# A change to a kernel

A Trainium2 kernel in raw Bass. Each change is traced through the code before it is run; then its result is given, and at the end why.

## The inputs

From the reference program:

~~~python
kernel_name = 'mk_xattn_ffn_d2_seqx_r8_b34d01'
~~~

The reference program's inputs, by name, type and shape:

~~~text
x: float32 [2, 512, 128]
ctx_1024: float32 [2, 77, 128]
L0_xattn_conv_w: float32 [4, 128, 128]
L0_xattn_conv_b: float32 [128]
L0_ffn_router_w: float32 [8, 128]
L0_ffn_router_b: float32 [8]
L0_ffn_W: float32 [8, 128, 256]
L0_ffn_V: float32 [8, 128, 256]
L0_ffn_W_out: float32 [8, 256, 128]
L1_xattn_Wq: float32 [128, 128]
L1_xattn_bq: float32 [128]
L1_xattn_Wk: float32 [128, 128]
L1_xattn_bk: float32 [128]
L1_xattn_Wv: float32 [128, 128]
L1_xattn_bv: float32 [128]
L1_xattn_Wo: float32 [128, 128]
L1_xattn_bo: float32 [128]
L1_ffn_router_w: float32 [160, 128]
L1_ffn_expert_bias: float32 [160]
L1_ffn_w_gate: float32 [160, 64, 128]
L1_ffn_w_down: float32 [160, 128, 64]
L1_ffn_w_gate_shared: float32 [64, 128]
L1_ffn_w_down_shared: float32 [128, 64]
~~~

## The kernel

This version passes the check below. Parts that the changes do not touch are left out, as marked.

~~~python
import concourse.bass as bass
from concourse import mybir
from contextlib import ExitStack
F32 = mybir.dt.float32
F32R = mybir.dt.float32r
BF16 = mybir.dt.bfloat16
ALU = mybir.AluOpType
ACT = mybir.ActivationFunctionType
AX = mybir.AxisListType
P = 128
B, T, C = 2, 512, 77
NT = B * T // P
HALF = 512
EPS = 1e-5
UNITS, RATE = 256, 4
NCONV = (C - RATE) // RATE + 1
CONV_ROWS = NCONV * RATE
E0, HID0, CAPACITY = 8, 256, 256
H, D = 16, 8
GROUPS, HG = 4, 4
STACK = 3 * HG * D
SCALE = D ** -0.5
E1, INTER, TOP, ROUTED_SCALE = 160, 64, 8, 2.5
UNITS0 = 2 * E0
# ... lines 25 to 29 left out
ROW_GROUPS, KT = 4, 4
# ... lines 31 to 52 left out
NSPLIT = _at
# ... lines 54 to 56 left out
RB0, BV, BO, EB = 0, E0, E0 + P, E0 + 2 * P
NROWS = E0 + 2 * P + E1
def build_program(nc, x, ctx, conv_w, conv_b, split_in, consts_in, rows_in, bqk_in, w0_in, sel0_in, w1_in, sel1_in, gate_dram,
                  out):
    stack = ExitStack()
    with stack:
        def sb(name, shape, dt=F32):
            return stack.enter_context(nc.sbuf_tensor(name, shape, dt))
        def sem(name):
            return stack.enter_context(nc.semaphore(name))
        resid = sb("resid", [P, NT, P])
# ... lines 68 to 79 left out
        par_hi = sb("par_hi", [P, NSPLIT], F32R)
# ... lines 81 to 83 left out
        rows = sb("rows", [P, NROWS])
# ... lines 85 to 100 left out
        NE = 8
        gate1 = sb("gate1", [P, 4, NT, E1])
        key1, prob1, rest1 = (gate1[:, i, :, :] for i in range(3))
        last1 = gate1[:, 3, :, :].rearrange("p n e -> p (n e)")
# ... lines 105 to 115 left out
        k3 = sb("k3", [STACK, GROUPS, B, C])
        k3_part = sb("k3_part", [STACK, GROUPS, B, C], F32R)
        stacks = sb("stacks", [P, GROUPS * NT * P + B * H * C], F32R)
        q_stack = stacks[:, 0:GROUPS * NT * P].rearrange("p (g t) -> p g t", g=GROUPS)
        k_stack = stacks[:, GROUPS * NT * P:GROUPS * NT * P + B * H * C].rearrange("p (b h c) -> p b h c", b=B, h=H)
# ... lines 121 to 129 stand in the diff
        prob_parts1 = turned[:, :].bitcast(BF16)[:, 0:3 * NT * BLOCK]\
            .rearrange("p (n g j e) -> p n g j e", n=NT, j=3, e=EC)
        spread = (turned[:, :], more_room[:, :], gate1[:, 2:4, :, :].rearrange("p a n e -> p (a n e)")[:, 0:4 * HALF])
        oT = sb("oT", [P, NT * P])
# ... lines 134 to 146 left out
        down_hi = chunks[2 * NUP:2 * NUP + NDOWN - 1] + [par_hi[:, NT * P:NT * P + HALF]]
# ... lines 148 to 153 left out
        waiting0 = [gated[:, :, :].rearrange(flat3), oT[:, :], silu_more[:, 0, :], silu_more[:, 1, :]]
# ... lines 155 to 158 left out
        h1_hi = [stacks[:, 2 * i * NT * P:(2 * i + 1) * NT * P] for i in range(NH1 - 1)] + [par_hi[:, 0:NT * P]]
        h1_lo = [stacks[:, (2 * i + 1) * NT * P:(2 * i + 2) * NT * P] for i in range(NH1 - 1)] + [par_lo[:, 0:NT * P]]
        shared_h = oT
        q_full = (gated[:, 0, :], gated[:, 1, :], hw[:, 0, :], hw[:, 1, :])
        yT = shifted[:, 0:NT, :].rearrange("p n d -> p (n d)")
        xT = yT
        psum = stack.enter_context(nc.psum_tensor("psum", [P, 8, HALF], F32))
        bank = [psum[:, i, :] for i in range(8)]
        acc = bank[6:8]
        def hi(name, a=0, b=None):
            s, e = SPLIT[name]
            return par_hi[:, s + a:(e if b is None else s + b)]
        def lo(name, a=0, b=None):
            s, e = SPLIT[name]
            return par_lo[:, s + a:(e if b is None else s + b)]
        def full(name):
            return par[:, slice(*SPLIT[name])]
# ... lines 176 to 182 stand in the diff
        conv_loaded = sem("conv_loaded")
        par_loaded = sem("par_loaded")
        par_late_loaded = sem("par_late_loaded")
# ... lines 186 to 191 left out
        dve_step = sem("dve_step")
        pool_step = sem("pool_step")
        var_ready = sem("var_ready")
        std_ready = sem("std_ready")
        xn_ready = sem("xn_ready")
        xT_psum = sem("xT_psum")
# ... lines 198 to 219 left out
        q_lo_ready = sem("q_lo_ready")
        q1_psum = sem("q1_psum")
        q1_hi_ready = sem("q1_hi_ready")
# ... lines 223 to 228 stand in the diff
        q_max_ready = [sem(f"q_max_ready{b}") for b in range(B)]
        scoresT_ready = sem("scoresT_ready")
        exp_done = sem("exp_done")
# ... lines 232 to 237 left out
        proj_done = sem("proj_done")
# ... lines 239 to 278 left out
        y_psum = sem("y_psum")
# ... lines 280 to 290 left out
        l0_silu = sem("l0_silu")
# ... lines 292 to 296 left out
        def unit0(u):
            if u < UNITS0 - 4:
                return divmod(u, 2)
            half, e = divmod(u - (UNITS0 - 4), 2)
            return E0 - 2 + e, half
        def by_part(a):
            return a.rearrange("p (i q) -> p i q", i=2)
# ... lines 304 to 314 stand in the diff
            return a[:, t0:t1, 0:BLOCK].rearrange("p n (g e) -> p n g e", e=EC)
        def period_gates(w):
            r, half, _ = pairs_of(w)
# ... lines 318 to 326 left out
        def pairs_of(w):
            r, i = divmod(w, PER1)
            half, first = divmod(i, 2)
            return r, half, 2 * first
        def load_shifted(eng, b):
# ... lines 332 to 336 left out
            for i, (dst, t, p0, p1, row) in enumerate(pieces):
                if i == 2:
                    eng.wait_ge(rows_zeroed, 2)
                eng.dma_start(dst[p0:p1, t, :], x[b, row:row + p1 - p0, :]).then_inc(shift_loaded, 16)
        block = stack.enter_context(nc.Block())
        @block.sync
        def _(sp):
# ... lines 344 to 347 left out
            sp.wait_ge(zeroed, 1)
            for b in range(B):
                sp.dma_start(addend[UNITS - NCONV - P:P, b * (NT // B) + 1, :],
                             conv_b.unsqueeze(0).broadcast_to([NCONV, P])).then_inc(add_loaded, 16)
                sp.dma_start(addend[T - C - 3 * P:P, b * (NT // B) + 3, :], ctx[b, :, :]).then_inc(add_loaded, 16)
# ... lines 353 to 365 left out
            def spread_gates(r, half):
# ... lines 367 to 375 left out
                for i in range(2):
                    src = rows_of[r % KT - 1, r // KT, i, :, half * HALF:(half + 1) * HALF]
                    sp.dma_start(spread[slot][i * INTER:(i + 1) * INTER, :].rearrange("p (g t) -> p g t", g=ROW_GROUPS),
                                 src.unsqueeze(0).broadcast_to([INTER, ROW_GROUPS, HALF])).then_inc(l1_spread[slot], 16)
# ... lines 380 to 393 left out
            for i, (t0, t1) in enumerate(((0, NT // 2), (NT // 2, NT // 2 + 2), (NT // 2 + 2, NT))):
                sp.wait_ge(out_ready, i + 1)
                sp.dma_start(out.rearrange("b t d -> (b t) d").rearrange("(n p) d -> p n d", p=P)[:, t0:t1, :],
                             resid[:, t0:t1, :]).then_inc(stored, 16)
            sp.wait_ge(stored, 48)
        @block.gpsimd
        def _(pool):
            steps = [0]
            def step(ins):
                steps[0] += 1
                ins.then_inc(pool_step, 1)
                pool.wait_ge(pool_step, steps[0])
            pool.memset(shifted[:, 0:NT, :].rearrange("p (n two) d -> p n two d", two=2)[:, :, 1, :], 0.0)\
                .then_inc(rows_zeroed, 1)
# ... lines 408 to 415 stand in the diff
                    .then_inc(par_lo_ready, 1)
            pool.wait_ge(par_loaded, 16)
            pool.wait_ge(par_hi_ready, 1)
            par_low(0, NEARLY)
            pool.wait_ge(const_loaded, 16)
            pool.tensor_copy(ident_bf[:, :], ident).then_inc(ident_cast, 1)
            pool.tensor_copy(tri_bf[:, :], const[:, TRI:TRI + E0 * E0]).then_inc(ident_cast, 1)
            def split_part(high, low, full, width, done, count):
                pool.tensor_tensor(high, full, const[:, ONES:ONES + 1].broadcast_to([P, width]), ALU.mult)\
                    .then_inc(done, 1)
                pool.wait_ge(done, count + 1)
                pool.tensor_tensor(low, full, high.bitcast(F32), ALU.subtract).then_inc(done, 1)
                pool.wait_ge(done, count + 2)
            def split0_up(r):
                up = slice(0, 2 * HID0)
                pool.wait_ge(l0_loaded[r % 2], 16 * (r // 2 + 1))
                wait(pool, l0_a, 2 * (r - 1))
                split_part(w_hi[r % 2][:, up], w_lo[r % 2][:, up], raw[r % 2][:, up], 2 * HID0, l0_up_split, 2 * r)
            def split0_down(r):
                down = slice(2 * HID0, 3 * HID0)
                wait(pool, l0_down, 2 * (r - 1))
                split_part(w_hi[r % 2][:, down], w_lo[r % 2][:, down], raw[r % 2][:, down], HID0, l0_down_split, 2 * r)
            def split1(r):
                pool.wait_ge(l1_loaded[r % 2], 16 * (r // 2 + 1))
                if r == 0:
                    pool.wait_ge(l0_down, UNITS0)
# ... lines 442 to 448 left out
            def low_weights1(r):
# ... lines 450 to 453 left out
                pool.tensor_tensor(down_lo[r % NDOWN], raw[r % 2][:, HALF:2 * HALF], down_hi[r % NDOWN].bitcast(F32),
                                   ALU.subtract).then_inc(l1_down_split, 2)
            def keys_low():
                low = slice(2 * HG * D, STACK)
                pool.wait_ge(k3_ready, 2 * GROUPS)
                pool.tensor_tensor(k3_part[low, :, :, :], k3[low, :, :, :], k3_part[low, :, :, :].bitcast(F32),
                                   ALU.subtract).then_inc(k3_parted, 1)
# ... lines 461 to 466 left out
            def queries1_low():
                mid = slice(HG * D, 2 * HG * D)
                for g in range(GROUPS):
                    pool.wait_ge(q1_hi_ready, g + 1)
                    pool.wait_ge(q1_full_ready, g + 1)
                    dst = q_stack[mid, g, T:2 * T]
                    pool.tensor_tensor(dst, q_full[g][mid, :], dst.bitcast(F32), ALU.subtract).then_inc(q1_lo_ready, 1)
            def rows_low():
                for half in range(2):
                    cols = slice(half * HALF, (half + 1) * HALF)
                    pool.wait_ge(xT_hi_ready, 4 + half + 1)
                    pool.tensor_tensor(xT_lo[:, cols], xT[:, cols], xT_hi[:, cols].bitcast(F32), ALU.subtract)\
                        .then_inc(xT_lo_ready, 1)
            def gate_rests():
                def rest(k):
                    t0, t1 = GATE_SETS[k]
                    pool.wait_ge(prob_hi_ready, k + 1)
                    pool.tensor_tensor(by_cell(rest1, t0, t1), by_cell(prob1, t0, t1), prob_parts1[:, t0:t1, :, 0, :],
                                       ALU.subtract).then_inc(rest_ready, 1)
                def low(k):
# ... lines 487 to 489 left out
                    pool.tensor_tensor(prob_parts1[:, t0:t1, :, 2, :], by_cell(rest1, t0, t1),
                                       prob_parts1[:, t0:t1, :, 1, :], ALU.subtract).then_inc(prob_low_ready, 1)
                last = len(GATE_SETS) - 1
                rest(0)
                for k in range(1, last + 1):
# ... lines 495 to 501 stand in the diff
            pool.wait_ge(chosen_ready, 1)
            split0_down(0)
            split0_down(1)
# ... lines 505 to 508 left out
            for r in range(2, E0):
                split0_up(r)
                split0_down(r)
# ... lines 512 to 518 stand in the diff
            for r in range(2, NUP):
                split1(r)
            rows_low()
# ... lines 522 to 525 left out
        def _(act):
            def ln_std(n, t0, t1):
                act.wait_ge(var_ready, n)
# ... lines 529 to 531 left out
            def high_half(n, half):
                act.wait_ge(xT_psum, 2 * (n - 1) + half + 1)
                act.activation(xT_hi[:, half * HALF:(half + 1) * HALF], bank[half], ACT.Copy).then_inc(xT_hi_ready, 1)
            def full_then_high(n, count):
                act.wait_ge(xT_psum, 2 * n - 1)
                act.activation(xT[:, 0:HALF], bank[0], ACT.Copy).then_inc(xT_ready[0], 1)
                for half in range(2):
                    act.wait_ge(xT_ready[half], count)
# ... lines 540 to 545 left out
            act.dma_start(rows[:, :], rows_in.broadcast_to([P, NROWS])).then_inc(rows_loaded, 16)
# ... lines 547 to 551 left out
            act.activation(par_hi[:, 0:NEARLY], par[:, 0:NEARLY], ACT.Copy).then_inc(par_hi_ready, 1)
# ... lines 553 to 559 left out
            act.activation(eb_hi[:, :], rows[0:1, EB:EB + E1], ACT.Copy).then_inc(eb_hi_ready, 1)
            act.wait_ge(par_late_loaded, 16)
            act.activation(par_hi[:, NEARLY:NSPLIT], par[:, NEARLY:NSPLIT], ACT.Copy).then_inc(par_hi_ready, 1)
            ln_std(2, 0, NT)
            full_then_high(1, 1)
            for g in range(GROUPS):
                act.wait_ge(k_psum, g // 2 * 2 + 2)
                for part, dst in ((slice(0, STACK), k3_part), (slice(2 * HG * D, STACK), k3)):
                    act.activation(dst[part, g, :, :], bank[2 + g // 2][part, (g % 2) * B * C:(g % 2 + 1) * B * C]
                                   .rearrange("p (b c) -> p b c", b=B),
                                   ACT.Identity, bias=bqk[part, GROUPS + g:GROUPS + g + 1]).then_inc(k3_ready, 1)
            act.preload_act_table(ACT.Silu)
            def silu0(u):
                act.wait_ge(l0_b, u + 1)
                wait(act, l0_gated, u - 1)
                act.activation(by_part(silu0_out[u % 2]), psum[:, 2:4, :], ACT.Silu).then_inc(l0_silu, 1)
            def high0(v):
                act.wait_ge(l0_hw, v + 1)
                wait(act, l0_down, v + 1 - NH0)
                act.activation(h0_hi[v % NH0], weighed0[v % 2], ACT.Copy).then_inc(l0_hi, 1)
            def stack_head(h):
                act.wait_ge(k3_parted, 1)
                act.activation(k_stack[0:STACK, :, h, :], k3_part[:, h // HG, :, :].bitcast(F32), ACT.Copy,
                               scale=const[0:STACK, HMASK + h % HG:HMASK + h % HG + 1]).then_inc(k_stack_ready, 1)
# ... lines 584 to 595 left out
            act.wait_ge(l0_down, UNITS0 - 2)
# ... lines 597 to 599 left out
            v = UNITS0 - 1
            for part in range(2):
                cols = slice(part * HALF, (part + 1) * HALF)
                act.wait_ge(l0_hw, v + part + 1)
                act.activation(h0_hi[v % NH0][:, cols], weighed0[v % 2][:, cols], ACT.Copy).then_inc(l0_hi, 1)
            high_half(2, 0)
            act.wait_ge(l0_down, UNITS0)
            act.activation(yT[:, HALF:2 * HALF], acc[1], ACT.Copy).then_inc(yT_ready[1], 1)
            for g in range(GROUPS):
                act.wait_ge(q_psum, g + 1)
                act.activation(q_stack[0:STACK, g, 0:T], bank[2 + g][0:STACK, :], ACT.Identity,
                               bias=bqk[:, g:g + 1]).then_inc(q_hi_ready, 1)
            def head_exp(i):
                act.wait_ge(scoresT_ready, i + 1)
                wait(act, pv_done, i // HG - 1)
                act.activation(exps[:, i % NE, :], bank[head_bank(i)][0:C, :], ACT.Exp, scale=SCALE).then_inc(exp_done, 1)
# ... lines 616 to 661 stand in the diff
            act.activation(oT[:, T:2 * T], bank[1], ACT.Copy).then_inc(oT_ready[1], 1)
            for half in range(2):
                ln_std_half(3, half)
# ... lines 665 to 742 left out
        def _(dve):
            steps = [0]
            def step(ins):
                steps[0] += 1
                ins.then_inc(dve_step, 1)
                dve.wait_ge(dve_step, steps[0])
# ... lines 749 to 763 left out
            def statistics_half(half):
                statistics(resid, range(half * NT // 2, (half + 1) * NT // 2)).then_inc(var_ready, 1)
# ... lines 766 to 768 left out
            def low_half(n, half):
                cols = slice(half * HALF, (half + 1) * HALF)
# ... lines 771 to 773 left out
            def conv_operand():
                dve.wait_ge(convT_psum, 1)
                dve.wait_ge(zeroed, 2)
                at = UNITS - NCONV - P
# ... lines 778 to 782 left out
            statistics(shifted, range(NT + B)).then_inc(var_ready, 1)
# ... lines 784 to 797 left out
            statistics(resid, with_conv).then_inc(var_ready, 1)
# ... lines 799 to 801 left out
            for half in range(2):
                cols = slice(half * HALF, (half + 1) * HALF)
# ... lines 804 to 812 left out
            def gate0(u, part=slice(0, 2)):
                n, cols = part.stop - part.start, slice(part.start * HALF, part.stop * HALF)
                dve.wait_ge(l0_silu, u + 1)
                dve.wait_ge(l0_a, u + 1)
                dve.tensor_tensor(waiting0[u % NWAIT0][:, cols].rearrange("p (i q) -> p i q", i=n),
                                  silu0_out[u % 2][:, cols].rearrange("p (i q) -> p i q", i=n), psum[:, part, :], ALU.mult)\
                    .then_inc(l0_gated, 1)
            def weigh0(v, part=slice(0, 2)):
                n, cols = part.stop - part.start, slice(part.start * HALF, part.stop * HALF)
                dve.wait_ge(l0_gated, v + part.stop if v == UNITS0 - 1 else v + 1)
                dve.wait_ge(l0_gates, v + 1)
                wait(dve, l0_hi, v - 1)
                wait(dve, l0_lo, v - 1)
                dve.tensor_tensor(weighed0[v % 2][:, cols].rearrange("p (i q) -> p i q", i=n),
                                  waiting0[v % NWAIT0][:, cols].rearrange("p (i q) -> p i q", i=n),
                                  bank[4 + v % 2].unsqueeze(1).broadcast_to([P, n, HALF]), ALU.mult).then_inc(l0_hw, 1)
            def low0(v, part=slice(0, 2)):
                cols = slice(part.start * HALF, part.stop * HALF)
                dve.wait_ge(l0_hi, v + part.start + 1)
                dve.tensor_tensor(h0_lo[v % NH0][:, cols], weighed0[v % 2][:, cols], h0_hi[v % NH0][:, cols].bitcast(F32),
                                  ALU.subtract).then_inc(l0_lo, 1)
            other = lg0_psum.unsqueeze(2).broadcast_to([P, NT, E0, E0])
            own = lg0[:, :, :].unsqueeze(3).broadcast_to([P, NT, E0, E0])
            dve.tensor_tensor(pair_gt[:, :, :, :], other, own, ALU.is_gt)
            step(dve.tensor_tensor(pair_eq[:, :, :, :], other, own, ALU.is_equal))
            flat = "p n a b -> p n (a b)"
            dve.wait_ge(ident_cast, 2)
            step(dve.tensor_tensor(pair_eq[:, :, :, :].rearrange(flat), pair_eq[:, :, :, :].rearrange(flat),
                                   tri_bf[:, :].unsqueeze(1).broadcast_to([P, NT, E0 * E0]), ALU.mult))
            step(dve.tensor_tensor(pair_gt[:, :, :, :], pair_gt[:, :, :, :], pair_eq[:, :, :, :], ALU.add))
            step(dve.tensor_reduce(rank0[:, :, :], pair_gt[:, :, :, :], AX.X, ALU.add))
            dve.tensor_scalar(chosen0[:, :, :], rank0[:, :, :], 2.0, None, ALU.is_lt).then_inc(chosen_ready, 1)
            dve.tensor_scalar(second0[:, :, :], rank0[:, :, :], 1.0, None, ALU.is_equal)
            dve.tensor_scalar(first0[:, :, :], rank0[:, :, :], 0.0, None, ALU.is_equal)
            step(dve.tensor_reduce(top0[:, 0, :], lg0[:, :, :], AX.X, ALU.max))
            step(dve.tensor_tensor(tmp0[:, :, :], lg0[:, :, :], second0[:, :, :], ALU.mult))
# ... lines 849 to 855 stand in the diff
                                  bank[4][0:C, b * P:(b + 1) * P].rearrange("p (h d) -> p h d", h=H),
                                  rows[0:C, BV:BV + P].rearrange("p (h d) -> p h d", h=H), ALU.add).then_inc(v_ready, 1)
            dve.wait_ge(tanh_ready, 1)
            dve.tensor_scalar(top0[:, 4, :], top0[:, 3, :], -0.5, 0.5, ALU.mult, ALU.add)
            step(dve.tensor_scalar(top0[:, 5, :], top0[:, 3, :], 0.5, 0.5, ALU.mult, ALU.add))
            dve.tensor_tensor(first0[:, :, :], first0[:, :, :],
                              top0[:, 4, :].unsqueeze(2).broadcast_to([P, NT, E0]), ALU.mult)
            step(dve.tensor_tensor(second0[:, :, :], second0[:, :, :],
                                   top0[:, 5, :].unsqueeze(2).broadcast_to([P, NT, E0]), ALU.mult))
            step(dve.tensor_tensor(comb0[:, :, :], first0[:, :, :], second0[:, :, :], ALU.add))
            gate0(0)
            dve.wait_ge(place_ready, 1)
            step(dve.scalar_tensor_tensor(comb0[:, :, :], bank[7][:, 0:NT * E0].rearrange("p (n e) -> p n e", n=NT),
                                          float(CAPACITY), comb0[:, :, :], ALU.is_lt, ALU.mult))
            rest = tmp0[:, :, :]
            step(dve.tensor_copy(parts0[:, :, 0, :], comb0[:, :, :]))
            step(dve.tensor_tensor(rest, comb0[:, :, :], parts0[:, :, 0, :], ALU.subtract))
            step(dve.tensor_copy(parts0[:, :, 1, :], rest))
            dve.tensor_tensor(parts0[:, :, 2, :], rest, parts0[:, :, 1, :], ALU.subtract).then_inc(parts0_ready, 1)
# ... lines 875 to 877 left out
            for u in range(2, UNITS0 - 1):
# ... lines 879 to 883 left out
            u = UNITS0 - 1
            parts = (slice(0, 1), slice(1, 2))
            weigh0(u - 1)
            for part in parts:
                gate0(u, part)
            low0(u - 1)
# ... lines 890 to 896 stand in the diff
                weigh0(u, part)
            normalise_half(2, 0)
            for part in parts:
                low0(u, part)
            low_half(2, 0)
            def query_low(g):
                mid = slice(HG * D, 2 * HG * D)
                dve.wait_ge(q_hi_ready, g + 1)
# ... lines 905 to 931 stand in the diff
                dve.wait_ge(pv_turned, n + 1)
                pv = bank[0].rearrange("p (t h d) -> p t h d", t=NT // B, h=HG)
                step(dve.reciprocal(inv[:, n % 2, :, :], pv[:, :, :, D]))
                dve.tensor_tensor(onat[:, t0:t0 + NT // B, g * HG * D:(g + 1) * HG * D].rearrange("p t (h d) -> p t h d", h=HG),
                                  pv[:, :, :, 0:D],
                                  inv[:, n % 2, :, :].unsqueeze(3).broadcast_to([P, NT // B, HG, D]), ALU.mult)\
                    .then_inc(onat_ready, 1)
            def copy_group(n):
# ... lines 940 to 986 stand in the diff
            add_half(1, 0, proj_done, 2)
            statistics_half(1)
            normalise_half(3, 1)
            dve.wait_ge(xT_psum, 6)
            dve.tensor_copy(xT[:, HALF:2 * HALF], bank[1]).then_inc(xT_ready[1], 1)
            def choose(k):
                t0, t1 = GATE_SETS[k]
# ... lines 994 to 1002 left out
                step(last)
                for t in range(t0, t1):
                    last = dve.match_replace(key1[:, t, :], best1[:, t, :], key1[:, t, :], -3e38)
                step(last)
                step(dve.tensor_scalar(mask1[:, t0:t1, :], key1[:, t0:t1, 0:BLOCK], -1e38, None, ALU.is_lt))
            def keep_chosen(k):
# ... lines 1009 to 1011 left out
                dve.tensor_tensor(parts1[:, t0:t1, :, 0:3 * EC].rearrange("p n c (j e) -> p (n c) j e", e=EC),
                                  prob_parts1[:, t0:t1, :, :, :].rearrange("p n g j e -> p (n g) j e"),
                                  mask1[:, t0:t1, :].rearrange("p n (g e) -> p (n g) e", e=EC).unsqueeze(2)
                                  .broadcast_to(shape), ALU.mult).then_inc(parts1_ready, 1)
# ... lines 1016 to 1029 left out
            def add_shared():
                dve.wait_ge(shared_down, 1)
                for half in range(2):
                    part = resid[:, half * NT // 2:(half + 1) * NT // 2, :]
# ... lines 1034 to 1073 left out
            def outputs(t0, t1, at):
                for t in range(t0, t1):
                    last = dve.scalar_tensor_tensor(resid[:, t, :], bank[at][:, (t % 4) * P:(t % 4 + 1) * P],
                                                    scale1[:, t:t + 1], resid[:, t, :], ALU.mult, ALU.add)
                last.then_inc(out_ready, 1)
            dve.wait_ge(shared_added, 1)
            dve.wait_ge(y_psum, 3)
            outputs(0, NT // 2, 0)
            dve.wait_ge(half_done, 2)
            for i in range(2):
                cols = slice(i * 2 * P, (i + 1) * 2 * P)
                dve.tensor_copy(yT[:, HALF:2 * HALF][:, cols], acc[1][:, cols]).then_inc(last_yT_ready, 1)
# ... lines 1086 to 1089 left out
        def _(pe):
            mm = nc.tensor.matmul
            def three(dst, w, rhs, start, stop):
                (wh, wl), (rh, rl) = w, rhs
# ... lines 1094 to 1102 stand in the diff
            def transpose_rows(before, t0=0, t1=NT):
                for t in range(t0, t1):
                    pe.wait_ge(xn_ready, before + t + 1)
                    last = nc.tensor.transpose(bank[t // 4][:, (t % 4) * P:(t % 4 + 1) * P], xn[:, t, :], ident)
                    if t % 4 == 3:
                        last.then_inc(xT_psum, 1)
            pe.wait_ge(const_loaded, 16)
            for b in range(B):
                pe.wait_ge(xn_ready, b + 1)
                last = nc.tensor.transpose(bank[0][:, b * P:(b + 1) * P], xn[:, NT + b, :], ident)
# ... lines 1113 to 1115 left out
            for b in range(B):
                for r in range(RATE):
                    last = mm(bank[1][:, b * P:(b + 1) * P], conv_x[:, b, r, :], conv_w_sb[:, r, :],
# ... lines 1119 to 1122 left out
            for g in range(GROUPS):
                c = (g * STACK, (g + 1) * STACK)
                three(bank[2 + g // 2][0:STACK, (g % 2) * B * C:(g % 2 + 1) * B * C],
                      (hi("wk", *c), lo("wk", *c)), (hi("ctxT"), lo("ctxT")), True, True).then_inc(k_psum, 1)
# ... lines 1127 to 1158 left out
            def b0(u):
# ... lines 1160 to 1162 left out
                wait(pe, l0_silu, u)
                ups0(u, HID0, 2, l0_b)
            def a0(u):
                pe.wait_ge(xT_lo_ready, 2)
                wait(pe, l0_gated, u)
                ups0(u, 0, 0, l0_a)
            def gates0(v):
# ... lines 1170 to 1174 left out
                wait(pe, l0_hw, v - 1)
                mm(bank[4 + v % 2], sel[e % 2][0:3 * E0, :], combT0[:, half * HALF:(half + 1) * HALF], start=True, stop=True)\
                    .then_inc(l0_gates, 1)
            def down0(v):
                e, half = unit0(v)
                pe.wait_ge(l0_down_split, 2 * e + 2)
                for part in range(2):
                    pe.wait_ge(l0_lo, v + 1 + (part if v == UNITS0 - 1 else 0))
# ... lines 1183 to 1188 left out
            def transpose_back(n, t0=0, t1=NT):
                for t in range(t0, t1):
                    pe.wait_ge(yT_ready[t // 4], n + 1)
                    last = nc.tensor.transpose(bank[t // 4][:, (t % 4) * P:(t % 4 + 1) * P], yT[:, t * P:(t + 1) * P],
                                               ident)
                    if t % 4 == 3:
                        last.then_inc(y_psum, 1)
            pe.wait_ge(k3_ready, 2 * GROUPS)
# ... lines 1197 to 1202 left out
            for u in range(2, UNITS0):
                for v in WEIGH0.get(u, (UNITS0 - 2, UNITS0 - 1)):
                    gates0(v)
                b0(u)
                a0(u)
                for v in WEIGH0.get(u - 1, ()):
                    down0(v)
# ... lines 1210 to 1219 stand in the diff
                c = (g * STACK, (g + 1) * STACK)
                pe.wait_ge(xT_lo_ready, 3)
                three(bank[2 + g][0:STACK, :], (hi("wq", *c), lo("wq", *c)), cols(0), True, True).then_inc(q_psum, 1)
            transpose_back(0, NT // 2, NT)
# ... lines 1224 to 1265 stand in the diff
                              exps[:, (n * HG + j) % NE, :], start=True, stop=True)
                last.then_inc(pv_done, 1)
            def turn_group(n):
                pe.wait_ge(pv_copied, n + 1)
                pe.wait_ge(q_max_ready[0], GROUPS)
                wait(pe, onat_ready, n)
                for t in range(NT // B):
                    last = nc.tensor.transpose(bank[0][:, t * P:(t + 1) * P], pv_sb[:, n % 2, t * P:(t + 1) * P], ident)
# ... lines 1274 to 1369 stand in the diff
                    pe.wait_ge(xT_ready[t // 4], 2)
                    last = mm(bank[logits_bank(k)][:, (t - t0) * E1:(t - t0 + 1) * E1], xT[:, t * P:(t + 1) * P], full("rw1"),
                              start=False, stop=t == t1 - 1)
                last.then_inc(logits1, 1)
            for half in range(2):
                mm(acc[half], full("wgs"), xT[:, half * HALF:(half + 1) * HALF], start=True, stop=True)\
# ... lines 1376 to 1400 left out
            def up1(h):
# ... lines 1402 to 1408 left out
                three(bank[i], (up_hi[r % NUP][:, c], up_lo[r % NUP][:, c]), cols(half), True, True).then_inc(l1_up, 1)
            def gates1(w):
                r, half, _ = pairs_of(w)
# ... lines 1412 to 1538 left out
~~~

## The check

Each version is built for the chip and then run in the instruction-level simulator with its race detector on. The run must end, and the outputs must be finite and agree with the reference within bounds. A version can fail by a data race, a semaphore race, a deadlock, NaN or inf, wrong values, a read of memory that it has not written, or a refusal by the build. The simulator fills memory that was never written with NaN and refuses most reads of bytes that still belong to an earlier tile. The race detector takes semaphore waits and drains, with what follows from them, as order. Queue order serves between TensorE's matmuls and transposes, except in the row-tile case below; on another engine it does not order a compute instruction's write after an earlier compute instruction's read, whatever the distance. It also counts as data races, when nothing orders them, two engines on one PSUM bank and 32-partition quadrant, reads included; two matmuls from different row tiles of one tiling mode into one bank and quadrant; and two Pool instructions in which different Q7 cores both read or both write the same 16 partitions, the cores being counted from each operand's start partition. A wait on an engine's compute instruction covers its earlier compute instructions. Most reads of SBUF or PSUM bytes last written under another tensor's name are refused, padding included.

## Change 1, to the kernel above

~~~diff
--- before.py
+++ after.py
@@ -121,9 +121,8 @@
         values_room = sb("values_room", [P, B * H * CELL])
         v_ones = values_room[0:C, :].rearrange("p (b h c) -> p b h c", b=B, h=H)
         nmax = sb("nmax", [P, NT, H])
+        nmax_pad = sb("nmax_pad", [P, 2, P])
         exps = gate1[0:C, :, :, :].rearrange("p a n e -> p (a n e)")[:, 0:NE * HALF].rearrange("p (i q) -> p i q", i=NE)
-        nmax_pad = gate1[:, :, :, :].rearrange("p a n e -> p (a n e)")[:, NE * HALF:NE * HALF + 2 * 4 * P]\
-            .rearrange("p (i t c) -> p i t c", i=2, t=NT // B)
         pv_sb = turned[:, 0:2 * HALF].rearrange("p (i q) -> p i q", i=2)
         inv = sb("inv", [P, 2, NT // B, HG])
         onat = turned[:, 2 * HALF:4 * HALF].rearrange("p (n d) -> p n d", d=P)
@@ -176,7 +175,6 @@
         ident = const[:, IDENT:IDENT + P]
         rows_zeroed = sem("rows_zeroed")
         zeroed = sem("zeroed")
-        pads_zeroed = sem("pads_zeroed")
         x_loaded = sem("x_loaded")
         shift_loaded = sem("shift_loaded")
         add_loaded = sem("add_loaded")
@@ -223,6 +221,8 @@
         q1_full_ready = sem("q1_full_ready")
         q1_lo_ready = sem("q1_lo_ready")
         scores_ready = sem("scores_ready")
+        halves_added = sem("halves_added")
+        bias_added = sem("bias_added")
         max_taken = sem("max_taken")
         nmax_ready = sem("nmax_ready")
         nmaxT_psum = sem("nmaxT_psum")
@@ -304,11 +304,15 @@
         def wait(eng, s, value):
             if value > 0:
                 eng.wait_ge(s, value)
-        STEPS, TILES = B * GROUPS, NT // B
         def head_bank(i):
             return (2, 3, 5)[i % 3]
         def values_bank(n):
-            return 4 if n < STEPS - 1 else 5
+            return 4 if n < B * GROUPS - 1 else 5
+        def scores_part(n):
+            if n < NT:
+                return n // 2, n % 2 * 2, 2, 2 + n % 2 * 2
+            t, g = divmod(n - NT, GROUPS)
+            return NT // B + t, g, 1, 6 + n % 2
         def logits_bank(k):
             return 2 + k
         def by_cell(a, t0, t1):
@@ -408,8 +412,9 @@
             pool.memset(shifted[:, NT:NT + B, :], 0.0).then_inc(rows_zeroed, 1)
             pool.memset(addend[:, :, :], 0.0).then_inc(zeroed, 1)
             pool.memset(conv_x[:, :, :, :], 0.0).then_inc(zeroed, 1)
+            pool.memset(nmax_pad[:, :, :], 0.0).then_inc(zeroed, 1)
             pool.memset(v_ones[:, :, :, :], 0.0).then_inc(zeroed, 1)
-            pool.wait_ge(zeroed, 3)
+            pool.wait_ge(zeroed, 4)
             pool.memset(v_ones[:, :, :, D:D + 1], 1.0).then_inc(zeroed, 1)
             def par_low(c0, c1):
                 pool.tensor_tensor(par_lo[:, c0:c1], par[:, c0:c1], par_hi[:, c0:c1].bitcast(F32), ALU.subtract)\
@@ -495,7 +500,6 @@
                     rest(k)
                     low(k - 1)
                 low(last)
-            pool.memset(nmax_pad[:, :, :, :], 0.0).then_inc(pads_zeroed, 1)
             split0_up(0)
             pool.wait_ge(xn_ready, 2 * NT + B)
             split0_up(1)
@@ -512,7 +516,11 @@
             bias_low()
             queries1_low()
             pool.wait_ge(q1_lo_ready, GROUPS)
-            pool.wait_ge(max_taken, B * GROUPS * (NT // B))
+            pool.wait_ge(halves_added, 2)
+            pool.tensor_tensor(resid[:, :, :], resid[:, :, :], rows[:, BO:BO + P].unsqueeze(1).broadcast_to([P, NT, P]),
+                               ALU.add).then_inc(bias_added, 1)
+            pool.wait_ge(bias_added, 1)
+            pool.wait_ge(max_taken, NT + NT // B * GROUPS)
             for r in range(2):
                 split1(r)
             pool.memset(parts1[:, :, :, :], 0.0).then_inc(parts1_zeroed, 1)
@@ -616,46 +624,38 @@
             def query1(g):
                 mid = slice(HG * D, 2 * HG * D)
                 act.wait_ge(q1_psum, g + 1)
-                act.activation(q_stack[0:STACK, g, T:2 * T], bank[1][0:STACK, :], ACT.Identity,
+                act.activation(q_stack[0:STACK, g, T:2 * T], bank[6 + g % 2][0:STACK, :], ACT.Identity,
                                bias=bqk[:, g:g + 1]).then_inc(q1_hi_ready, 1)
-                act.activation(q_full[g][mid, :], bank[1][mid, :], ACT.Identity,
+                act.activation(q_full[g][mid, :], bank[6 + g % 2][mid, :], ACT.Identity,
                                bias=bqk[mid, g:g + 1]).then_inc(q1_full_ready, 1)
             def maxima(g):
-                act.wait_ge(nmaxT_psum, g + 1)
+                act.wait_ge(nmaxT_psum, NT // B)
                 act.activation(q_stack[STACK:P, g, 0:T], bank[0][STACK:P, :], ACT.Copy).then_inc(q_max_ready[0], 1)
             def copy_group(n):
                 act.wait_ge(pv_done, n + 1)
                 wait(act, pv_turned, n - 1)
                 act.activation(pv_sb[:, n % 2, :], bank[values_bank(n)], ACT.Copy).then_inc(pv_copied, 1)
-            maxima(0)
             ln_std_half(2, 1)
             act.preload_act_table(ACT.Exp)
-            for i in range(0, 4):
+            high_half(2, 1)
+            for g in range(GROUPS):
+                query1(g)
+            maxima(0)
+            maxima(1)
+            head_exp(0)
+            maxima(2)
+            head_exp(1)
+            maxima(3)
+            for i in range(2, 7):
                 head_exp(i)
-            maxima(1)
-            high_half(2, 1)
-            for i in range(4, 7):
+            copy_group(0)
+            for i in range(7, 11):
                 head_exp(i)
-            query1(0)
-            head_exp(7)
-            copy_group(0)
-            maxima(2)
-            for i in range(8, 11):
+            copy_group(1)
+            for i in range(11, 14):
                 head_exp(i)
-            query1(1)
-            head_exp(11)
-            copy_group(1)
-            maxima(3)
-            for i in range(12, 15):
-                head_exp(i)
-            query1(2)
-            head_exp(15)
             copy_group(2)
-            query1(3)
-            for i in range(16, 21):
-                head_exp(i)
-            copy_group(3)
-            for i in range(21, B * H):
+            for i in range(14, B * H):
                 head_exp(i)
             act.preload_act_table(ACT.Sqrt)
             act.wait_ge(oT_psum, 2)
@@ -849,7 +849,7 @@
             step(dve.tensor_reduce(top0[:, 1, :], tmp0[:, :, :], AX.X, ALU.add))
             dve.tensor_tensor(top0[:, 2, :], top0[:, 1, :], top0[:, 0, :], ALU.subtract).then_inc(diff_ready, 1)
             dve.wait_ge(v_psum, 1)
-            dve.wait_ge(zeroed, 4)
+            dve.wait_ge(zeroed, 5)
             dve.wait_ge(rows_loaded, 32)
             for b in range(B):
                 dve.tensor_tensor(v_ones[:, b, :, 0:D],
@@ -890,7 +890,12 @@
             def add_half(half, at, ready, value):
                 part = resid[:, half * NT // 2:(half + 1) * NT // 2, :]
                 dve.wait_ge(ready, value)
-                step(dve.tensor_tensor(part, part, bank[at].rearrange("p (n d) -> p n d", d=P), ALU.add))
+                last = dve.tensor_tensor(part, part, bank[at].rearrange("p (n d) -> p n d", d=P), ALU.add)
+                if ready is y_psum:
+                    last.then_inc(halves_added, 1)
+                    dve.wait_ge(halves_added, value)
+                else:
+                    step(last)
             add_half(0, 0, y_psum, 1)
             statistics_half(0)
             for part in parts:
@@ -905,27 +910,23 @@
                 dst = q_stack[mid, g, 0:T]
                 dve.scalar_tensor_tensor(dst, bank[2 + g][mid, :], bqk[mid, g:g + 1], dst.bitcast(F32),
                                          ALU.add, ALU.subtract).then_inc(q_lo_ready, 1)
-            def take_max(k, t0, t1):
-                b, g = divmod(k, GROUPS)
-                for t in range(t0, t1):
-                    n = k * TILES + t
-                    dve.wait_ge(scores_ready, n + 1)
-                    dve.tensor_reduce(nmax[:, b * TILES + t, g * HG:(g + 1) * HG],
-                                      bank[6 + n % 2][:, 0:HG * C].rearrange("p (h c) -> p h c", h=HG),
-                                      AX.X, ALU.max, negate=True).then_inc(max_taken, 1)
-            def part_max(k):
-                b, g = divmod(k, GROUPS)
-                dve.wait_ge(max_taken, (k + 1) * TILES)
-                if k == 0:
-                    dve.wait_ge(pads_zeroed, 1)
-                wait(dve, nmaxT_psum, k - 1)
-                src = nmax[:, b * TILES:(b + 1) * TILES, g * HG:(g + 1) * HG]
-                dst, low = (nmax_pad[:, k % 2, :, STACK + i * H + g * HG:STACK + i * H + (g + 1) * HG] for i in range(2))
-                step(dve.tensor_copy(dst.bitcast(F32R), src))
-                dve.tensor_tensor(low.bitcast(F32R), src, dst, ALU.subtract).then_inc(nmax_ready, 1)
             def copy_max(g):
-                dve.wait_ge(nmaxT_psum, GROUPS + g + 1)
+                dve.wait_ge(nmaxT_psum, NT)
                 dve.tensor_copy(q_stack[STACK:P, g, T:2 * T], bank[1][STACK:P, :]).then_inc(q_max_ready[1], 1)
+            def take_max(n):
+                t, g, count, at = scores_part(n)
+                dve.wait_ge(scores_ready, n + 1)
+                dve.tensor_reduce(nmax[:, t, g * HG:(g + count) * HG].rearrange("p (k h) -> p k h", k=count),
+                                  psum[:, at:at + count, 0:HG * C].rearrange("p k (h c) -> p k h c", h=HG),
+                                  AX.X, ALU.max, negate=True).then_inc(max_taken, 1)
+                if g + count < GROUPS:
+                    return
+                dve.wait_ge(max_taken, n + 1)
+                wait(dve, nmaxT_psum, t - 1)
+                dst = nmax_pad[:, t % 2, STACK:STACK + H]
+                step(dve.tensor_copy(dst.bitcast(F32R), nmax[:, t, :]))
+                dve.tensor_tensor(nmax_pad[:, t % 2, STACK + H:P].bitcast(F32R), nmax[:, t, :], dst, ALU.subtract)\
+                    .then_inc(nmax_ready, 1)
             def normalise_group(n):
                 b, g = divmod(n, GROUPS)
                 t0 = b * (NT // B)
@@ -940,47 +941,44 @@
                 dve.wait_ge(pv_done, n + 1)
                 wait(dve, pv_turned, n - 1)
                 dve.tensor_copy(pv_sb[:, n % 2, :], bank[values_bank(n)]).then_inc(pv_copied, 1)
-            def whole_max(k):
-                take_max(k, 0, TILES)
-                part_max(k)
-            def max_and_copy(k):
-                take_max(k, 0, TILES // 2)
-                copy_max(k - 1 - GROUPS)
-                take_max(k, TILES // 2, TILES)
-                part_max(k)
             query_low(0)
             query_low(1)
             add_half(1, 1, y_psum, 2)
-            statistics_half(1)
-            whole_max(0)
             query_low(2)
             query_low(3)
-            whole_max(1)
+            statistics_half(1)
+            take_max(0)
+            take_max(1)
             normalise_half(2, 1)
+            take_max(2)
+            take_max(3)
             low_half(2, 1)
-            whole_max(2)
-            whole_max(3)
-            whole_max(4)
-            max_and_copy(5)
+            for n in range(4, NT):
+                take_max(n)
+            for n in range(NT, NT + 3 * GROUPS):
+                take_max(n)
             normalise_group(0)
-            max_and_copy(6)
+            for n in range(NT + 3 * GROUPS, NT + 4 * GROUPS):
+                take_max(n)
             normalise_group(1)
-            step(dve.tensor_tensor(resid[:, :, :], resid[:, :, :],
-                                   rows[:, BO:BO + P].unsqueeze(1).broadcast_to([P, NT, P]), ALU.add))
+            copy_max(0)
             normalise_group(2)
+            copy_max(1)
+            copy_max(2)
+            copy_group(3)
+            copy_max(3)
+            normalise_group(3)
             copy_group(4)
-            max_and_copy(7)
-            normalise_group(3)
-            copy_max(3)
-            copy_group(5)
-            normalise_group(4)
             dve.wait_ge(oT_psum, 1)
             dve.tensor_copy(oT[:, 0:T], bank[6]).then_inc(oT_ready[0], 1)
+            normalise_group(4)
+            copy_group(5)
+            dve.wait_ge(bias_added, 1)
+            add_half(0, 7, proj_done, 1)
+            normalise_group(5)
             copy_group(6)
-            normalise_group(5)
-            add_half(0, 7, proj_done, 1)
+            normalise_group(6)
             copy_group(7)
-            normalise_group(6)
             normalise_group(7)
             statistics_half(0)
             normalise_half(3, 0)
@@ -1094,9 +1092,6 @@
                 mm(dst, wh, rh, start=start, stop=False)
                 mm(dst, wh, rl, start=False, stop=False)
                 return mm(dst, wl, rh, start=False, stop=stop)
-            def filler(at, count):
-                for _ in range(count):
-                    mm(bank[at], hi("wq", 0, P), par_hi[:, 0:HALF], start=True, stop=True)
             def cols(half):
                 c = slice(half * HALF, (half + 1) * HALF)
                 return xT_hi[:, c], xT_lo[:, c]
@@ -1210,10 +1205,6 @@
             pe.wait_ge(l0_gated, UNITS0 + 1)
             transpose_back(0, 0, NT // 2)
             down0(UNITS0 - 2)
-            pe.wait_ge(l0_silu, UNITS0)
-            filler(2, 4)
-            pe.wait_ge(var_ready, 3)
-            filler(2, 5)
             transpose_rows(2 * NT + B, 0, NT // 2)
             down0(UNITS0 - 1)
             for g in range(GROUPS):
@@ -1224,42 +1215,39 @@
             def queries1(g):
                 c = (g * STACK, (g + 1) * STACK)
                 pe.wait_ge(xT_lo_ready, 4)
-                wait(pe, q1_full_ready, g)
-                three(bank[1][0:STACK, :], (hi("wq", *c), lo("wq", *c)), cols(1), True, True).then_inc(q1_psum, 1)
-            def scores(k, t0, t1):
-                b, g = divmod(k, GROUPS)
-                if b == 0:
-                    pe.wait_ge(q_lo_ready, g + 1)
+                wait(pe, q1_full_ready, g - 1)
+                three(bank[6 + g % 2][0:STACK, :], (hi("wq", *c), lo("wq", *c)), cols(1), True, True).then_inc(q1_psum, 1)
+            def scores(n):
+                t, g0, count, at = scores_part(n)
+                b = t // (NT // B)
+                if n < NT:
+                    pe.wait_ge(q_lo_ready, g0 + count)
                 else:
-                    pe.wait_ge(q1_lo_ready, g + 1)
-                for t in range(t0, t1):
-                    n = k * TILES + t
-                    wait(pe, max_taken, n - 1)
-                    mm(bank[6 + n % 2][:, 0:HG * C], q_stack[0:STACK, g, (b * TILES + t) * P:(b * TILES + t + 1) * P],
-                       k_stack[0:STACK, b, g * HG:(g + 1) * HG, :].rearrange("p h c -> p (h c)"),
-                       start=True, stop=True).then_inc(scores_ready, 1)
-            def turn_max(k):
-                b, g = divmod(k, GROUPS)
-                pe.wait_ge(nmax_ready, k + 1)
-                wait(pe, q_max_ready[b], g)
-                if k == GROUPS:
-                    pe.wait_ge(q1_full_ready, GROUPS)
-                for t in range(TILES):
-                    last = nc.tensor.transpose(bank[b][:, t * P:(t + 1) * P], nmax_pad[:, k % 2, t, :], ident)
-                last.then_inc(nmaxT_psum, 1)
+                    pe.wait_ge(q1_lo_ready, GROUPS)
+                wait(pe, max_taken, n - 1)
+                for k in range(count):
+                    g = g0 + k
+                    last = mm(bank[at + k][:, 0:HG * C], q_stack[0:STACK, g, t * P:(t + 1) * P],
+                              k_stack[0:STACK, b, g * HG:(g + 1) * HG, :].rearrange("p h c -> p (h c)"),
+                              start=True, stop=True)
+                last.then_inc(scores_ready, 1)
+            def turn_max(t):
+                pe.wait_ge(nmax_ready, t + 1)
+                nc.tensor.transpose(bank[t // 4][:, (t % 4) * P:(t % 4 + 1) * P], nmax_pad[:, t % 2, :], ident)\
+                    .then_inc(nmaxT_psum, 1)
             def heads(i0, i1):
                 for i in range(i0, i1):
                     b, h = divmod(i, H)
                     pe.wait_ge(q_max_ready[b], h // HG + 1)
                     if i == 0:
-                        pe.wait_ge(q_lo_ready, GROUPS)
+                        pe.wait_ge(max_taken, NT)
                     wait(pe, exp_done, i - 2)
                     mm(bank[head_bank(i)][0:C, :], k_stack[:, b, h, :], q_stack[:, h // HG, b * T:(b + 1) * T],
                        start=True, stop=True).then_inc(scoresT_ready, 1)
             def values(n):
                 b, g = divmod(n, GROUPS)
                 pe.wait_ge(exp_done, HG * (n + 1))
-                if n < STEPS - 1:
+                if n < B * GROUPS - 1:
                     wait(pe, pv_copied, n)
                 for j in range(HG):
                     last = mm(bank[values_bank(n)][CELL * j:CELL * (j + 1), :], v_ones[:, b, g * HG + j, :],
@@ -1274,96 +1262,105 @@
                 last.then_inc(pv_turned, 1)
             def turn_output(b):
                 pe.wait_ge(onat_ready, (b + 1) * GROUPS)
-                if b == 0:
-                    pe.wait_ge(max_taken, STEPS * TILES)
-                else:
-                    pe.wait_ge(q_max_ready[1], GROUPS)
+                pe.wait_ge(max_taken, NT + NT // B * GROUPS)
+                pe.wait_ge(q_max_ready[1], GROUPS)
                 for t in range(NT // B):
                     last = nc.tensor.transpose(bank[(6, 1)[b]][:, t * P:(t + 1) * P], onat[:, b * (NT // B) + t, :], ident)
                 last.then_inc(oT_psum, 1)
             def project(b):
                 pe.wait_ge(oT_ready[b], 1)
-                if b == 0:
-                    pe.wait_ge(max_taken, STEPS * TILES)
                 for t in range(NT // B):
                     c = slice((b * (NT // B) + t) * P, (b * (NT // B) + t + 1) * P)
                     last = mm(bank[(7, 0)[b]][:, t * P:(t + 1) * P], oT[:, c], full("wo"), start=True, stop=True)
                 last.then_inc(proj_done, 1)
             pe.wait_ge(k_stack_ready, H)
             pe.wait_ge(k_rows_ready, B)
-            scores(0, 0, 4)
-            filler(0, 3)
-            scores(1, 0, 2)
-            filler(0, 3)
+            for n in range(3):
+                scores(n)
             turn_max(0)
-            scores(1, 2, 4)
-            heads(0, 4)
-            scores(2, 0, 2)
+            transpose_rows(2 * NT + B, NT // 2, NT)
+            for n in range(3, 6):
+                scores(n)
             turn_max(1)
-            transpose_rows(2 * NT + B, NT // 2, NT)
-            heads(4, 7)
-            scores(2, 2, 4)
             queries1(0)
+            queries1(1)
+            scores(6)
+            scores(7)
+            turn_max(2)
+            queries1(2)
+            queries1(3)
+            turn_max(3)
+            heads(0, 1)
+            scores(NT)
+            scores(NT + 1)
+            heads(1, 2)
+            scores(NT + 2)
+            heads(2, 3)
+            scores(NT + 3)
+            heads(3, 4)
+            scores(NT + 4)
+            scores(NT + 5)
+            heads(4, 5)
+            turn_max(4)
+            scores(NT + 6)
+            heads(5, 6)
+            scores(NT + 7)
+            scores(NT + 8)
+            heads(6, 7)
             values(0)
             heads(7, 8)
-            scores(3, 0, 2)
-            turn_max(2)
-            scores(3, 2, 4)
-            heads(8, 11)
-            queries1(1)
+            scores(NT + 9)
+            turn_max(5)
+            heads(8, 9)
+            scores(NT + 10)
+            heads(9, 10)
+            scores(NT + 11)
+            turn_group(0)
+            scores(NT + 12)
+            heads(10, 11)
+            scores(NT + 13)
             values(1)
             heads(11, 12)
-            scores(4, 0, 2)
-            turn_max(3)
-            scores(4, 2, 4)
-            heads(12, 15)
-            queries1(2)
+            turn_max(6)
+            scores(NT + 14)
+            heads(12, 13)
+            scores(NT + 15)
+            turn_group(1)
+            heads(13, 14)
             values(2)
+            heads(14, 15)
+            turn_max(7)
             heads(15, 16)
-            turn_group(0)
-            queries1(3)
-            scores(5, 0, 2)
-            turn_max(4)
-            scores(5, 2, 4)
-            heads(16, 19)
+            turn_group(2)
+            heads(16, 17)
             values(3)
-            heads(19, 20)
-            turn_group(1)
-            scores(6, 0, 2)
-            turn_max(5)
-            scores(6, 2, 4)
-            heads(20, 23)
-            turn_group(2)
+            heads(17, 21)
+            turn_group(3)
+            heads(21, 22)
             values(4)
+            heads(22, 23)
+            turn_output(0)
             heads(23, 24)
-            turn_group(3)
-            scores(7, 0, 2)
-            turn_max(6)
-            scores(7, 2, 4)
-            heads(24, 27)
+            turn_group(4)
+            heads(24, 25)
             values(5)
-            heads(27, 28)
-            turn_group(4)
-            turn_max(7)
-            turn_output(0)
-            heads(28, 31)
+            heads(25, 26)
+            project(0)
+            heads(26, 27)
+            turn_group(5)
+            heads(27, 30)
             values(6)
-            heads(31, 32)
-            turn_group(5)
-            project(0)
+            heads(30, 32)
+            turn_group(6)
             values(7)
-            turn_group(6)
             turn_group(7)
             turn_output(1)
             project(1)
-            filler(5, 4)
             pe.wait_ge(eb_lo_ready, 1)
             for k, (t0, t1) in enumerate(GATE_SETS):
                 for i, part in enumerate((eb_hi, eb_lo)):
                     mm(bank[logits_bank(k)][:, 0:(t1 - t0) * E1].rearrange("p (n e) -> p n e", e=E1), ones_row[:, :],
                        part[:, :].unsqueeze(1).broadcast_to([1, t1 - t0, E1]), start=i == 0, stop=False)
-            pe.wait_ge(var_ready, 6)
-            filler(5, 4)
             transpose_rows(3 * NT + B)
             for k, (t0, t1) in enumerate(GATE_SETS):
                 for t in range(t0, t1):
~~~

### Trace

1. Hunks in order.
 - `nmax_pad` leaves `gate1` and becomes its own `[P, 2, P]` tensor (1024 B a partition).
 - `pads_zeroed` goes; `halves_added` and `bias_added` come.
 - `scores_part(n)` maps 24 score steps.
 - Pool: a `nmax_pad` memset on `zeroed` (wait 3→4), the late memset removed, a bias add into `resid`, `max_taken` wait 24.
 - ACT: `query1` reads banks 6/7, `maxima` waits 4, new order.
 - DVE: `zeroed` wait 5, `add_half` on `halves_added`, new `take_max`/`copy_max`, bias add removed, new order.
 - PE: `filler` and its waits removed, `queries1` in banks 6/7, `scores`, `turn_max`, `heads`, `turn_output`, `project` and the schedule changed.

2. Is `nmax_pad` zeroed before use? `zeroed` counts addend 1, conv_x 2, pad 3, v_ones 4, then ones 5. The older waits of 1 and 2 still name the same memsets. DVE waits for 5 long before `take_max`, which covers the pad. Columns: STACK = 96, high 96:112, low 112:128 = P. All 128 columns are written under this name. The old zeros in `gate1` reached only columns 4096 to 5119, under an alias; no printed reader depends on them.

3. `scores_part`: n=0 → t 0, g 0, count 2, banks 2,3; n=1 → g 2, banks 4,5; n=7 → t 3, banks 4,5; n=8 → t 4, g 0, bank 6; n=23 → t 7, g 3, bank 7. Total increments of `max_taken`: 8+16 = 24, matching `NT + NT // B * GROUPS`.

4. Banks 2 to 5 held the q projections. `scores(0)` waits `q_lo_ready` 2, and `query_low(0/1)` itself waits `q_hi_ready`, so ACT and DVE are both finished with banks 2,3. `scores(1)` waits 4. `scores(2)` rewrites banks 2,3 after `wait(pe, max_taken, 1)`. Each later n waits n-1, which covers n-2; except at n=8 and 9 (step 6), that is its bank's last reader.

5. Removed `l0_silu` wait: could q matmuls overwrite bank 2 under `silu0(15)`? They wait `xT_lo_ready` 3, given by `low_half(2, 0)`, which follows `gate0(15)` and its `l0_silu` wait on DVE. Closed. The `var_ready` waits stood before fillers; `transpose_rows` has its own `xn_ready` wait.

6. `queries1` in banks 6,7: the previous contents are `acc`. The transposes on PE have waited `yT_ready[0]` and `yT_ready[1]`, so both copies are over. g=2 waits `q1_full_ready` 1, g=3 waits 2; `query1(g)` increments that after its second read. `scores(8)` waits `q1_lo_ready` 4, and Pool waits `q1_full_ready` for each g, so ACT has left banks 6,7.

7. `take_max` operands: the output is `[P,2,4]` (or `[P,1,4]`), the input `[P,2,4,77]` from PSUM, reduced on X. That is one PSUM input on DVE, legal, and three free dimensions fit. The same-engine read of `nmax` follows `dve.wait_ge(max_taken, n + 1)`; the low part follows `step`. Slot t%2: t=2 waits `nmaxT_psum` 1, t=7 waits 6, which is turn 5, the last user of slot 1.

8. `turn_max(t)`: t 0..3 go to bank 0, 4..7 to bank 1. Bank 0's previous data was read by `high_half(2,0)` and `low_half(2,0)`; PE waited `xT_lo_ready` 3. Bank 1's was read by `low_half(2,1)`, and PE waited 4. `maxima` waits 4 turns; PE's next bank 0 write, `turn_group(0)`, waits `q_max_ready[0]` 4. `copy_max` waits 8; PE's next bank 1 write, in `turn_output(1)`, waits `q_max_ready[1]` 4. No two engines meet in a bank.

9. `heads`: i=0 lost its `q_lo_ready` wait, but `scores(1)` took 4 on the same queue. The new `max_taken` 8 frees banks 2 to 5 from `take_max`. Row selection: bank 0 now holds every head's maximum when copied, where previously only the needed group had to be there; the values a head needs are present. The mask rows written for `k_rows_ready` are left out.

10. The bias add on Pool is the riskiest move: could it write `resid` while DVE still reads it in `statistics_half(1)` or `normalise_half(2, 1)`? Pool passes `q1_lo_ready` 4, hence `q1_hi_ready` from ACT, hence `q1_psum`, hence PE's `xT_lo_ready` 4, given by DVE's `low_half(2, 1)`, later than both. A wait covers DVE's earlier instructions. The RAW is covered by `halves_added` 2, which also carries DVE's `rows_loaded` 32 for `rows`. Afterwards DVE waits `bias_added` before `add_half(0, 7, …)`. The operands are SBUF only, legal for Pool. `halves_added` gets 1, is waited, then 2: no ambiguous count.

11. `pv_copied` has two writers, ACT for 0..2 and DVE for 3..7. DVE's copy 3 waits `pv_done` 4; `values(3)` waits `pv_copied` 3. So the increments are ordered.

12. Deadlock, opening. PE: scores 0,1,2 (2 needs take 0), turn 0 (take 1), transposes (`normalise_half(2,1)`, after take 1; its std from ACT is no longer behind `maxima(0)`). Scores 3,4,5, turn 1. DVE's `low_half(2,1)` needs ACT's `high_half`, which needs only those transposes. Then queries, scores 6,7, turns 2,3. ACT runs the four `query1` calls, then the maxima; head 0 needs the first.

13. Middle. Take 11 needs turn count 3; `turn_max(4)` needs take 11, and scores 11 was issued before it. Take 19 needs 5. `scores(20)` needs take 18, before `normalise_group(0)`; `scores(21)` needs take 20, behind `pv_turned` 1, and `turn_group(0)` precedes it. `values(2)` needs `exp_done` 12, while ACT has copied group 1 with `pv_done` 2 in hand. Head 16 needs `copy_max(0)`, behind `normalise_group(1)` and turns 0..7, all issued. Head 20 needs `copy_max(1)`, behind `turn_group(2)`, issued.

14. End. `turn_group(3)` needs DVE's copy 3 (`values(3)` issued). `turn_output(0)` needs `onat_ready` 4, behind `turn_group(3)`. `turn_group(4)` needs copy 4, before the oT wait. `project(0)` gets its copy after `turn_output(0)`. `turn_group(5)` needs copy 5, behind `turn_group(4)`. `turn_group(6)` needs copy 6, behind `proj_done` 1, `bias_added` and `turn_group(5)`. `values(7)` uses bank 5, whose last head, 29, is covered by `exp_done` 32. The chain ends.

15. `turn_output(0)` in bank 6 and `project(0)` in bank 7: `max_taken` 24 precedes both on the queue. `project(1)` in bank 0 follows `onat_ready` 8.

16. Pool's `max_taken` wait before `split1` ends earlier in PE's order than before; the targets of `split1` are partly left out, and the printed names do not overlap what heads still read. The SBUF total cannot be formed; growth is 1 KiB.

17. Weighing: no printed line fails. The riskiest access is Pool's write to `resid`, closed by `pool.wait_ge(q1_lo_ready, GROUPS)` together with `halves_added` 2. What remains is the unseen space total and the unseen aliases. The forecast is a pass.

Verdict before the run: it passes the check (chance of passing: 84 in 100).

### Result

The version failed with a data race.

~~~text
PsumBankConflict: PSUM bank conflict (core 0): DVE READ(psum) and the earlier PE WRITE(psum) both use PSUM bank 0, partitions 0-31, and nothing orders them: the earlier instruction is PE instruction #566 and engine DVE is only synchronized with PE instructions through #556.
Prior Instruction I-3764 :  PE Matmult wait:S[xn_ready]>=30 out=[dt.float32@psum_set+384:[[4096, 128], [1, 128]]] in=[dt.float32@const_set:[[468, 128], [1, 128]], dt.float32@xn_set+384:[[1280, 128], [1, 128]]] start_tensor_calc=True stop_tensor_calc=True is_transpose=True tile_size=(128, 128) tile_position=(0, 0)  update:S[xT_psum]++1
Current Instruction I-2154 : DVE TensorTensor wait:S[proj_done]>=2 out=[dt.float32@resid_set+512:[[1024, 128], [1, 512]]] in=[dt.float32@resid_set+512:[[1024, 128], [1, 512]], dt.float32@psum_set:[[4096, 128], [1, 512]]] op=AluOpType.add  update:S[dve_step]++1
~~~

## Trying a fix

The message pairs two accesses to bank 0. The current one is DVE's `add_half(1, 0, proj_done, 2)`, which reads the projection. The earlier one is PE instruction #566, the t = 3 transpose of `transpose_rows(3 * NT + B)`: its `xn_ready` value is 26 + 3 + 1 = 30. DVE is synchronized with PE only through #556. `normalise_half(3, 0)` precedes `add_half(1, 0, ...)` on DVE, so 30 arrives before that read. The change removed `pe.wait_ge(var_ready, 6)` together with the fillers. `var_ready` counts 1, 2, then halves 3, 4, 5, 6, and the sixth, from `statistics_half(1)`, follows the read. The repair can order the transposes after the read; that wait does so without moving DVE work. The removed wait for 3 is not needed: `add_half(0, 0, y_psum, 1)` precedes `normalise_half(2, 0)`.

~~~diff
--- before.py
+++ after.py
@@ -1362,4 +1362,5 @@
                     mm(bank[logits_bank(k)][:, 0:(t1 - t0) * E1].rearrange("p (n e) -> p n e", e=E1), ones_row[:, :],
                        part[:, :].unsqueeze(1).broadcast_to([1, t1 - t0, E1]), start=i == 0, stop=False)
+            pe.wait_ge(var_ready, 6)
             transpose_rows(3 * NT + B)
             for k, (t0, t1) in enumerate(GATE_SETS):
~~~

With `var_ready` at 6, DVE has finished reading bank 0 before PE transposes into it. No cycle arises: `add_half(1, 0, ...)` needs only `proj_done` 2, already issued by PE, and `normalise_half(3, 0)` needs statistics and ACT, not these transposes. No semaphore count or space total changes. The remaining risk is a second fault that the first one hid, likely in the left-out aliases of the last phase. That weighs little. Chance of passing: 89 in 100.

The patched version passed the check.

The run confirms that the wait closes the race and that no second fault stood behind it in the simulator; the patched version was not run on a chip. The patch cures the fault and keeps the fillers out. It orders a little more than the race needs: the half-0 transposes now wait for `statistics_half(1)` as well as the add. Placing `normalise_half(3, 0)` after `add_half(1, 0, proj_done, 2)` is another place to mend; no run tested it.

## Why change 1 failed

The deciding rule is in the check and in the Trainium skill's page "PSUM — Partial Sum Buffer": two engines may not meet on one PSUM bank and quadrant. Before the change only the wait beside the last filler kept the transposes behind DVE's read of the projection. A chip is exposed too (not run): an overlap raises `PSUM_COLLISION`, and transposes that land earlier overwrite the projection before it is added.

The trace in hindsight. Step 5 went wrong: "The `var_ready` waits stood before fillers; `transpose_rows` has its own `xn_ready` wait." It assumed that the waits served only the fillers and that the source's readiness also frees the destination. That holds for the removed wait of 3, not for the wait of 6.

Step 15 checked what came before `project(1)` in bank 0, not who writes there next. Step 8's "No two engines meet in a bank" was therefore too wide. Step 14 followed the chain for deadlock and stopped before the transposes. Step 17's "no printed line fails" is false for the same reason: the removed wait, the order on DVE and the transposes are all printed.

A harmless slip in step 13: `scores(21)` waits `max_taken` 20, which is take 19; take 20 is what `scores(22)` needs.

To carry over. When a wait is removed, whatever stands beside it, count that semaphore to the instruction that raises it and check whether any later access on the waiting engine relied on it. A wait for a transpose's source does not by itself show that its destination bank has been read; it does so only where the instruction that raises the semaphore is ordered after that read.
